# A change to a kernel

A Trainium2 kernel in raw Bass. Each change is traced through the code before it is run; then its result is given, and at the end why.

## The inputs

From the reference program:

~~~python
kernel_name = 'mk_decoder_preln_d2_seqx_r4_0ae1ba'
~~~

The reference program's inputs, by name, type and shape:

~~~text
x: float32 [2, 1024, 256]
ctx_1024: float32 [2, 77, 256]
mask_BxS2_bf0: bool [2, 77]
L0_attn_norm_w: float32 [256]
L0_attn_W_in: float32 [1024, 256]
L0_attn_conv_w: float32 [512, 1, 4]
L0_attn_conv_b: float32 [512]
L0_attn_W_x: float32 [192, 512]
L0_attn_W_dt: float32 [512, 64]
L0_attn_b_dt: float32 [512]
L0_attn_A_log: float32 [512, 64]
L0_attn_Dp: float32 [512]
L0_attn_W_out: float32 [256, 512]
L0_xattn_W_q: float32 [256, 256]
L0_xattn_W_k: float32 [256, 256]
L0_xattn_W_v: float32 [256, 256]
L0_xattn_W_o: float32 [256, 256]
L0_ffn_ln1_w: float32 [256]
L0_ffn_ln1_b: float32 [256]
L0_ffn_ln2_w: float32 [256]
L0_ffn_ln2_b: float32 [256]
L0_ffn_conv_w: float32 [256, 1, 3]
L0_ffn_attn_w: float32 [256, 768]
L0_ffn_proj_w: float32 [256, 256]
L0_ffn_router_w: float32 [256, 4]
L0_ffn_expert_wv: float32 [4, 256, 2048]
L0_ffn_expert_proj: float32 [4, 1024, 256]
L1_attn_w_qkv: float32 [768, 256]
L1_attn_w_proj: float32 [256, 256]
L1_attn_b_proj: float32 [256]
L1_xattn_W: float32 [256, 256]
L1_xattn_b: float32 [256]
L1_ffn_W1: float32 [1024, 256]
L1_ffn_b1: float32 [1024]
L1_ffn_W2: float32 [256, 1024]
L1_ffn_b2: float32 [256]
~~~

## The kernel

This version passes the check below. Parts that the changes do not touch are left out, as marked.

~~~python
from contextlib import ExitStack
import concourse.bass as bass
from concourse import mybir
F32 = mybir.dt.float32
BF16 = mybir.dt.bfloat16
I32 = mybir.dt.int32
ALU = mybir.AluOpType
ACT = mybir.ActivationFunctionType
AX = mybir.AxisListType
P = 128
B, T, D = 2, 1024, 256
N = B * T
C = D // P
W = 512
NCH = N // W
CPB = T // W
DI, DS, DC, DR = 512, 64, 4, 64
CI = DI // P
PAIR = 2
DB = P // PAIR
G, NB = DS // PAIR, DI // DB
QT = W // P
H, DK = 16, 16
S2 = 77
E_, FF = 4, 1024
TAPS = 3
EPS = 1e-5
# ... lines 28 to 33 left out
class Signal:
    def __init__(self, sem):
        self.sem, self.base = sem, 0
    def at(self, k):
        return self.base + k
    def passed(self, k):
        self.base += k
class Core:
    def __init__(self, nc, ctx):
        self.nc, self.ctx, self.signals, self.names = nc, ctx, {}, 0
    def sb(self, name, shape, dt=F32, ctx=None):
        self.names += 1
        return (ctx or self.ctx).enter_context(self.nc.sbuf_tensor(f"{name}_{self.names}", shape, dt))
    def sig(self, name):
        if name not in self.signals:
            self.signals[name] = Signal(self.ctx.enter_context(self.nc.semaphore(name)))
        return self.signals[name]
def spread(ap, k):
    p, n = ap.shape
    return ap.rearrange("p (a n) -> p a n", a=1).broadcast_to([p, k, n])
def load(k, pairs):
    moved = k.sig("moved")
    with k.nc.Block() as block:
        @block.sync
        def _(sp):
            for dst, src in pairs:
# ... lines 60 to 71 stand in the diff
        r0 = k.sb("norm_r0", [P, NCH, W], ctx=ctx)
        r0sq = k.sb("norm_r0sq", [P, NCH, W], ctx=ctx)
        rstd = k.sb("norm_rstd", [P, NCH, W], ctx=ctx)
        first = k.sb("norm_first", [P, 1], ctx=ctx)
        block = ctx.enter_context(nc.Block())
        body = dst if centre else src
        VAR = NCH
        BY_POOL = NCH // 2
        def chunk(t, c):
            return t[:, :, c * W:(c + 1) * W]
        if loads:
            moved = k.sig("moved")
            @block.sync
            def _(sp):
                for to, source in loads:
                    sp.dma_start(to, source).then_inc(moved.sem, 16)
                for to, source in later:
                    sp.dma_start(to, source).then_inc(later_in.sem, 16)
                sp.wait_ge(moved.sem, moved.at(16 * len(loads)))
        @block.tensor
        def _(pe):
            def means(c):
                for b in range(C):
                    mm = pe.matmul(ps[:, c, :], k.inv[:, :], src[:, b, c * W:(c + 1) * W],
                                   start=(b == 0), stop=(b == C - 1))
                mm.then_inc(mean_ready.sem, 1)
            def variances(c):
                pe.wait_ge(squared.sem, squared.at(c + 1))
                for b in range(C):
                    mm = pe.matmul(ps[:, VAR + c, :], k.inv[:, :], sq[:, c, b, :], start=(b == 0), stop=(b == C - 1))
                mm.then_inc(var_ready.sem, 1)
            for c in range(NCH + 1):
                if centre and c < NCH:
# ... lines 105 to 110 stand in the diff
                dve.wait_ge(mean_ready.sem, mean_ready.at(c + 1))
                dve.tensor_tensor(chunk(dst, c), chunk(src, c), spread(ps[:, c, :], C),
                                  ALU.subtract).then_inc(centred.sem, 1)
            def invert(c):
                dve.wait_ge(var_ready.sem, var_ready.at(c + 1))
                dve.wait_ge(root_squared.sem, root_squared.at(c + 1))
                dve.scalar_tensor_tensor(rstd[:, c, :], ps[:, VAR + c, :], float(eps), r0sq[:, c, :],
                                         ALU.add, ALU.mult).then_inc(newton.sem, 1)
                dve.wait_ge(newton.sem, newton.at(c + 1))
                dve.wait_ge(halved.sem, halved.at(c + 1))
                dve.scalar_tensor_tensor(rstd[:, c, :], rstd[:, c, :], 3.0, r0[:, c, :], ALU.subtract, ALU.mult)\
                   .then_inc(rstd_ready.sem, 1)
            def scale(c):
                dve.wait_ge(rstd_ready.sem, rstd_ready.at(c + 1))
                dve.tensor_tensor(chunk(dst, c), chunk(body, c), spread(rstd[:, c, :], C),
                                  ALU.mult).then_inc(scaled_dve.sem, 1)
            for c in range(NCH + 2):
                if centre and c < NCH:
                    centre_chunk(c)
                if c >= 2:
# ... lines 131 to 136 stand in the diff
                if centre:
                    act.wait_ge(centred.sem, centred.at(c + 1))
                act.activation(sq[:, c, :, :], chunk(body, c), ACT.Square).then_inc(squared.sem, 1)
            def root(c):
                act.wait_ge(var_ready.sem, var_ready.at(c + 1))
                act.activation(r0[:, c, :], ps[:, VAR + c, :], ACT.Abs_reciprocal_sqrt,
                               bias=k.eps[:, 0:1] if eps == EPS else k.eps[:, 1:2]).then_inc(root_ready.sem, 1)
# ... lines 144 to 147 left out
            def affine_chunk(c):
                if c < BY_POOL:
                    act.wait_ge(scaled.sem, scaled.at(c + 1))
                else:
                    act.wait_ge(scaled_dve.sem, scaled_dve.at(c - BY_POOL + 1))
                for b in range(C):
                    x = dst[:, b, c * W:(c + 1) * W]
                    act.activation(x, x, ACT.Identity, scale=weight[:, b:b + 1],
                                   bias=bias[:, b:b + 1] if bias is not None else 0.0).then_inc(normed.sem, 1)
            act.activation(first[:], k.eps[:, 0:1], ACT.Abs_reciprocal_sqrt).then_inc(root_ready.sem, 1)
            for c in range(NCH + 1):
                if c < NCH:
                    square(c)
                if c:
                    root(c - 1)
# ... lines 163 to 168 stand in the diff
                pool.memset(to, value).then_inc(filled.sem, 1)
                pool.wait_ge(filled.sem, filled.at(n + 1))
            for c in range(BY_POOL):
                pool.wait_ge(rstd_ready.sem, rstd_ready.at(c + 1))
                if not centre:
                    pool.wait_ge(squared.sem, squared.at(c + 1))
                pool.tensor_tensor(chunk(dst, c), chunk(body, c), spread(rstd[:, c, :], C),
                                   ALU.mult).then_inc(scaled.sem, 1)
            pool.wait_ge(scaled.sem, scaled.at(BY_POOL))
        ctx.pop_all().close()
    if centre:
        mean_ready.passed(NCH)
        centred.passed(NCH)
    for s in (squared, var_ready, root_squared, newton, halved, rstd_ready):
        s.passed(NCH)
    root_ready.passed(NCH + 1)
    scaled.passed(BY_POOL)
    scaled_dve.passed(NCH - BY_POOL)
    if affine:
        normed.passed(NCH * C)
# ... lines 189 to 198 stand in the diff
        self.attended, self.pairs, self.fetches = attended, pairs, fetches
def project(k, tiles, banks=8, pending=None, beside=()):
    nc, ps = k.nc, k.ps
    own = len(tiles)
    if pending:
        tiles = tiles + pending.tiles
    summed = k.sig("summed")
    taken = {"act": k.sig("taken_act"), "dve": k.sig("taken_dve")}
    followed, went_by = k.sig("followed"), k.sig("went_by")
    done = {"act": 0, "dve": 0}
    count = []
    for t in tiles:
        done[t.engine] += 1
        count.append(done[t.engine])
    with nc.Block() as block:
        @block.tensor
        def _(pe):
            for n, t in enumerate(tiles):
                if n >= banks:
                    old = tiles[n - banks]
                    pe.wait_ge(taken[old.engine].sem, taken[old.engine].at(count[n - banks]))
                if n >= own:
                    pe.wait_ge(pending.attended.sem, pending.attended.at(2 * pending.needs[n - own]))
                for i, (lhs, rhs) in enumerate(t.products):
                    mm = pe.matmul(ps[0:t.rows, n % banks, 0:t.cols], lhs, rhs, start=(i == 0),
                                   stop=(i == len(t.products) - 1))
                mm.then_inc(summed.sem, 1)
        def take_all(eng, name):
            for n, t in enumerate(tiles):
                if pending and name == "dve" and n == min(own, banks):
                    pending.normalise(eng)
                if t.engine == name:
                    eng.wait_ge(summed.sem, summed.at(n + 1))
                    t.take(eng, ps[0:t.rows, n % banks, 0:t.cols]).then_inc(taken[name].sem, 1)
                    if t.then:
                        eng.wait_ge(taken[name].sem, taken[name].at(count[n]))
                        t.then(eng).then_inc(followed.sem, 1)
        @block.scalar
        def _(act):
            take_all(act, "act")
        @block.vector
        def _(dve):
            for n, step in enumerate(beside):
# ... lines 242 to 247 stand in the diff
            def _(sp):
                pending.fetch(sp)
    summed.passed(len(tiles))
    went_by.passed(len(beside))
    followed.passed(sum(1 for t in tiles if t.then))
    for name in taken:
        taken[name].passed(done[name])
# ... lines 255 to 259 left out
def copy_to(dst, func=ACT.Copy, scale=1.0):
    return lambda eng, bank: eng.activation(dst, bank, func, scale=scale)
def dve_copy_to(dst):
    return lambda eng, bank: eng.tensor_copy(dst, bank)
def steps(k, name, ops):
    chain = k.sig(name)
    with k.nc.Block() as block:
        def run(eng, mine):
            for n, (who, call) in enumerate(ops):
                if who == mine:
                    if n:
                        eng.wait_ge(chain.sem, chain.at(n))
                    call(eng).then_inc(chain.sem, 1)
            eng.wait_ge(chain.sem, chain.at(len(ops)))
        @block.vector
        def _(dve):
            run(dve, "dve")
        @block.scalar
        def _(act):
            run(act, "act")
        @block.gpsimd
        def _(pool):
            run(pool, "pool")
    chain.passed(len(ops))
# ... lines 284 to 298 left out
def mamba(k, a):
    X = k.X
    with ExitStack() as ctx:
        room = [k.sb(n, [P, QT, NB, PAIR, DB], ctx=ctx) for n in ("dbu_even", "dbu_odd")]
        flat = [r[:, :, :, :, :].rearrange("p a b c d -> p (a b c d)") for r in room]
        XN = flat[0].rearrange("p (c n) -> p c n", c=C)
# ... lines 305 to 310 left out
        norm(k, X, XN, loads=weights + [(w_out[:], a["w_out"]), (vec[:], a["mamba_vec"]), (A[:], a["a_log"]),
                                        (rms_w[:], a["rms_w"])])
        add_into(k, X, XN)
        norm(k, XN, XN, centre=False, eps=EPS_F32, weight=rms_w)
# ... lines 315 to 319 left out
    at = [sum(sizes[:n]) for n in range(4)]
# ... lines 321 to 324 left out
def mamba_batch(k, b, a, room, flat, w, w_out, vec, A, diag, ctx):
    X = k.X
# ... lines 327 to 342 left out
    tiles = []
    for h in range(CPB):
        for m in range(C):
            prods = [(w_out[:, c, m * P:(m + 1) * P], zs[:, c, h * W:(h + 1) * W]) for c in range(CI)]
# ... lines 347 to 349 left out
def scan_inputs(k, b, flat, xn, w, vec, A, diag, zs, du_t, b_t, near, first_dbu, ctx):
    nc, ps = k.nc, k.ps
# ... lines 352 to 361 left out
    summed, taken, taken_dve = k.sig("summed"), k.sig("taken_act"), k.sig("taken_dve")
# ... lines 363 to 377 left out
        return tile[0] == "C" or tile[0] == "du" and tile[1] == 1
# ... lines 379 to 381 left out
    def bank(tile):
        return ps[:, index[tile] % 8, :]
    def softplus(dve, h):
        cols = slice(h * W, (h + 1) * W)
        x, e = delta[:, :, cols], e_[:, h]
        n = h * SOFT
        for f, (_, b) in enumerate(LOG1P_PAIRS):
# ... lines 389 to 391 left out
            dve.scalar_tensor_tensor(poly[:], square[:, (h * PAIRS + f) % ROOM], b, poly[:] if f else e,
                                     ALU.add, ALU.mult).then_inc(soft.sem, 1)
        dve.wait_ge(soft.sem, soft.at(n + PAIRS))
        dve.scalar_tensor_tensor(poly[:], e, LOG1P_REAL, poly[:], ALU.add, ALU.mult).then_inc(soft.sem, 1)
        dve.wait_ge(soft.sem, soft.at(n + PAIRS + 1))
        dve.wait_ge(taken.sem, taken.at(take_no["delta", h, CI - 1]))
        dve.scalar_tensor_tensor(x, poly[:], LOG1P_LEAD, x, ALU.mult, ALU.add).then_inc(soft.sem, 1)
        dve.wait_ge(soft.sem, soft.at(n + PAIRS + 2))
        dve.wait_ge(u_stored.sem, u_stored.at(16 * (h + 1)))
        dve.tensor_tensor(u[:, :, cols], x, u[:, :, cols], ALU.mult).then_inc(soft.sem, 1)
    with nc.Block() as block:
        @block.tensor
        def _(pe):
            if b:
                pe.wait_ge(again.sem, again.at(16 * 4))
            for n, (kind, h, m) in enumerate(order):
                if n >= 8:
                    old = order[n - 8]
                    sem = taken_dve if by_dve(old) else taken
                    pe.wait_ge(sem.sem, sem.at(take_no[old]))
# ... lines 412 to 417 left out
                elif kind == "delta":
                    if m == 0:
                        pe.wait_ge(taken.sem, taken.at(take_no["low", h, 0]))
# ... lines 421 to 430 left out
                else:
                    o, rows = (DR + DS, DS) if kind == "C" else (0, P)
# ... lines 433 to 437 left out
                mm.then_inc(summed.sem, 1)
        @block.scalar
        def _(act):
            def take(kind, h, m, dst, func, source=None, **kw):
                tile = (kind, h, m)
                act.wait_ge(summed.sem, summed.at(index[tile] + 1))
                act.activation(dst, bank(tile) if source is None else source, func, **kw).then_inc(taken.sem, 1)
# ... lines 445 to 455 left out
            def magnitude_of(h):
                for m in range(CI):
                    act.wait_ge(summed.sem, summed.at(index["delta", h, m] + 1))
# ... lines 459 to 463 left out
            def silu_u(h):
                for m in range(CI):
                    act.wait_ge(convolved.sem, convolved.at(h * CI + m + 1))
                    x = u[:, m, h * W:(h + 1) * W]
                    act.activation(x, x, ACT.Silu, bias=vec[:, m, DC:DC + 1]).then_inc(u_ready.sem, 1)
# ... lines 469 to 480 left out
            def first_products():
# ... lines 482 to 485 left out
                for t in range(QT):
                    act.wait_ge(taken.sem, taken.at(take_no["du", 0, t]))
# ... lines 488 to 513 left out
        def _(dve):
            def convolve(h):
                for m in range(CI):
                    x = u[:, m, h * W:(h + 1) * W]
                    dve.wait_ge(taken.sem, taken.at(take_no["xm", h, m]))
# ... lines 519 to 525 left out
            def take(tile, dst, rows=P):
                dve.wait_ge(summed.sem, summed.at(index[tile] + 1))
                dve.tensor_copy(dst, bank(tile)[0:rows, :]).then_inc(taken_dve.sem, 1)
# ... lines 529 to 538 left out
        def _(pool):
            if b == 0:
# ... lines 541 to 544 left out
                pool.tensor_scalar(A[:], A[:], -1.0, None, ALU.mult).then_inc(prepared.sem, 1)
# ... lines 546 to 559 left out
                sp.wait_ge(taken_dve.sem, taken_dve.at(take_no["C", h, 0]))
# ... lines 561 to 601 left out
def spread_delta(k, sp, b, h, to, here):
    rows = k.d_rows[b].rearrange("(b d) t -> d b t", d=DB)
    for n in range(PAIR):
        sp.dma_start(to[n * DB:(n + 1) * DB, :, :], rows[:, :, h * W:(h + 1) * W]).then_inc(here.sem, 16)
def scan(k, b, A, room, du_t, b_t, near, diag, zs, reload, ctx):
    nc, ps = k.nc, k.ps
# ... lines 608 to 621 left out
    weighed, summed, carried = k.sig("weighed"), k.sig("states_summed"), k.sig("carried")
# ... lines 623 to 626 left out
    def count(signal, q, i, per, n):
        return i * per + signal.at(q * LOOPS * per + n)
    def at(i, n):
        return slice(i + n, i + n + 1) if isinstance(i, int) else bass.ds(i + n, 1)
# ... lines 631 to 636 left out
    def product(q, i, g, n, t):
# ... lines 638 to 641 left out
        chunk = q * QT + t
        return (room[(g + 1) % 2][:, t, :, n, :], du_t[:, chunk, :].rearrange("p (b d) -> p b d", d=DB),
                b_t[:, chunk, at(i * (GB * PAIR), (g + 1) * PAIR + n)])
    with nc.Block() as block:
# ... lines 646 to 734 left out
        def _(pe):
# ... lines 736 to 754 left out
            def sums(q, i, quad):
# ... lines 756 to 760 left out
                mm.then_inc(summed.sem, 1)
# ... lines 762 to 787 left out
class Job:
    def __init__(self, q, kk, v, out):
        self.q, self.kk, self.v, self.out = q, kk, v, out
def attention(k, jobs, nk, causal, recip, lag, wo, ctx):
    nc, ps = k.nc, k.ps
# ... lines 793 to 796 left out
    for job in jobs:
        job.qx = k.sb("qx", [P, 2, C, T], ctx=ctx)
        job.kx = k.sb("kx", [P, 2, C, nk], ctx=ctx)
        job.vh = k.sb("vh", [P, GROUPS, 4, KT, 2 * DK], ctx=ctx)
# ... lines 801 to 809 left out
    def fetch_sums(queue, here, pair):
        e, qc, c = places[pair]
        cols = slice(qc * W, (qc + 1) * W)
        parts = k.o_rows[e, c, :, :, cols].rearrange("(j w) r t -> w j r t", w=2)
        queue.dma_start(jobs[e].q[:, c, cols], parts[0]).then_inc(here.sem, 16)
        queue.dma_start(recip[:, pair % SLOTS, :], parts[1]).then_inc(here.sem, 16)
    def normalise(dve, pair):
# ... lines 817 to 825 left out
        dve.tensor_tensor(x, x, inverse, ALU.mult).then_inc(attended.sem, 1)
    steps_of, ends = [], []
    for job in jobs:
# ... lines 829 to 837 left out
    with ExitStack() as c2:
# ... lines 839 to 841 left out
        def _(pe):
            def scores(s):
                job, qc, group, t, first, _, _ = steps_of[s]
# ... lines 845 to 848 left out
                for j in range(4):
                    m = 2 * s + j // 2
                    rows = slice(32 * j, 32 * j + 32)
# ... lines 852 to 860 left out
            def sums(s):
                job, qc, group, t, first, opens, closes = steps_of[s]
# ... lines 863 to 923 left out
    tiles, needs = [], []
    for e, job in enumerate(jobs):
        for h in range(CPB):
            for m in range(C):
                prods = [(wo[:, c, m * P:(m + 1) * P], job.q[:, c, h * W:(h + 1) * W]) for c in range(C)]
# ... lines 929 to 933 left out
def maxima(k, jobs, nk, causal, prob, ctx):
    nc, ps = k.nc, k.ps
# ... lines 936 to 942 left out
    NJ = len(jobs)
    fills = []
# ... lines 945 to 954 left out
    with ExitStack() as c2:
        negmax = k.sb("negmax", [P, NJ, TILES, H], ctx=c2)
        far = k.sb("negmax_far", [P, NJ, TILES, H], ctx=c2)
        rows = k.sb("max_rows", [H, NJ, T], ctx=c2)
        block = c2.enter_context(nc.Block())
        @block.scalar
        def _(act):
            for job in jobs:
                act.activation(job.qx[:, 0], job.q, ACT.Copy, scale=k.heads[:, 0:1]).then_inc(masked_act.sem, 1)
                act.activation(job.kx[:, 0], job.kk, ACT.Identity, scale=k.heads[:, 2:3],
                               bias=k.heads[:, 4:5]).then_inc(masked_act.sem, 1)
        @block.gpsimd
        def _(pool):
            pool.wait_ge(masked_act.sem, masked_act.at(2 * NJ))
            pool.wait_ge(masked_dve.sem, masked_dve.at(2 * NJ))
            for e, job in enumerate(jobs):
                pool.memset(job.vh[:], 1.0).then_inc(v_spread.sem, 1)
# ... lines 972 to 1009 left out
        def _(dve):
            for job in jobs:
                dve.tensor_scalar(job.qx[:, 1], job.q, k.heads[:, 1:2], None, ALU.mult).then_inc(masked_dve.sem, 1)
# ... lines 1013 to 1027 left out
            dve.tensor_copy(rows[:].rearrange("p e t -> p (e t)"),
                            ps[0:H, 0:NJ * CPB, :].rearrange("p a b -> p (a b)")).then_inc(copied.sem, 1)
        @block.sync
        def _(sp):
            sp.wait_ge(copied.sem, copied.at(1))
            for e, job in enumerate(jobs):
                for group in range(H // 4):
                    c, par = divmod(group, 2)
                    first = 16 * (1 - par)
                    sp.dma_start(job.qx[first:P:32, par, c, :], rows[4 * group:4 * group + 4, e, :])\
# ... lines 1038 to 1046 left out
    turned.passed(1)
    copied.passed(1)
    max_in.passed(16 * NJ * H // 4)
def add_bank(x):
    return lambda eng, bank: eng.tensor_tensor(x, x, bank, ALU.add)
def cross(k, a):
    X = k.X
    with ExitStack() as ctx:
# ... lines 1055 to 1061 stand in the diff
            kk = k.sb("kk", [P, C, S2], ctx=ctx)
            v = k.sb("v", [P, 1, D], ctx=ctx)
# ... lines 1064 to 1079 stand in the diff
    X = k.X
    with ExitStack() as ctx:
        H2 = k.sb("H2", [P, C, N], ctx=ctx)
        vec = k.sb("ffn_vec", [P, C, 4 + TAPS], ctx=ctx)
        with ExitStack() as c1:
            norm(k, X, H2, loads=[(vec[:], a["ffn_vec"])])
            HN = k.sb("HN", [P, C, N], ctx=c1)
            w = k.sb("w_attn", [P, C, 5 * D], ctx=c1)
            wo = k.sb("w_proj", [P, C, D], ctx=c1)
            rope = k.sb("rope", [P, 2, T], ctx=c1)
            norm(k, H2, HN, weight=vec[:, :, 0], bias=vec[:, :, 1],
                 loads=[(w[:], a["ffn_attn"]), (wo[:], a["ffn_proj"]), (rope[:], a["rope"])])
            qs = [k.sb("q", [P, C, T], ctx=c1) for b in range(B)]
            recip = k.sb("recip", [P, 2, W], ctx=c1)
            pending = None
            for b in range(B):
                with ExitStack() as c2:
                    pending = causal_batch(k, b, HN, H2, vec, w, wo, rope, qs[b], recip, pending, c2)
            project(k, [], pending=pending)
        experts(k, a, H2, vec)
def causal_batch(k, b, HN, H2, vec, w, wo, rope, q, recip, pending, ctx):
    kk = k.sb("kk", [P, C, T], ctx=ctx)
    v = k.sb("v", [P, T // P, D], ctx=ctx)
    with ExitStack() as c2:
# ... lines 1104 to 1106 left out
        for c in range(C):
            x = HN[:, c, b * T:(b + 1) * T]
            ops.append(("dve", lambda e, c=c, x=x: e.tensor_scalar(hc[:, c, :], x, vec[:, c, 6:7], None, ALU.mult)))
# ... lines 1110 to 1112 left out
        steps(k, "chain", ops)
        tiles = []
        for h in range(CPB):
            cols = slice(h * W, (h + 1) * W)
            for n, (dst, table, into) in enumerate(((q, 0, None), (turned[:, 0], 1, q), (kk, 0, None),
                                                    (turned[:, 1], 1, kk))):
                for m in range(C):
                    prods = [(w[:, c, n * D + m * P:n * D + (m + 1) * P], hc[:, c, cols]) for c in range(C)]
                    x, y = dst[:, m, cols], into[:, m, cols] if into else None
                    tiles.append(Tile(prods, "dve", lambda e, bank, x=x, table=table, cols=cols:
                                      e.tensor_tensor(x, bank, rope[:, table, cols], ALU.mult),
                                      then=(lambda e, x=x, y=y: e.tensor_tensor(y, y, x, ALU.add)) if into else None))
            for t in range(4 * h, 4 * h + 4):
                prods = [(hc[:, c, t * P:(t + 1) * P], w[:, c, 4 * D:5 * D]) for c in range(C)]
                tiles.append(Tile(prods, "act", copy_to(v[:, t, :]), cols=D))
        project(k, tiles, pending=pending)
    return attention(k, [Job(q[:], kk[:], v, H2[:, :, b * T:(b + 1) * T])], T, True, recip, 3, wo, ctx)
def experts(k, a, H2, vec):
    nc, ps, X = k.nc, k.ps, k.X
    FT = FF // P
    TT = N // P
    NT = TT + E_ - 1
    with ExitStack() as ctx:
# ... lines 1136 to 1138 left out
        rows = k.sb("rows", [P, TT, D], ctx=ctx)
        wr = k.sb("w_router", [P, C, E_], ctx=ctx)
        before = k.sb("before", [P, P], ctx=ctx)
# ... lines 1142 to 1146 left out
        norm(k, H2, HN, weight=vec[:, :, 2], bias=vec[:, :, 3],
             loads=[(wr[:], a["router"]), (before[:], a["before"]), (counts[:], a["tile_counts"]),
                    (xs, k.zeros[:].rearrange("p (a d) -> p a d", a=1).broadcast_to([P, NT, D]))],
             later=[(wv[:], a["expert_wv"]), (wp[:], a["expert_proj"])], later_in=weights_in)
# ... lines 1151 to 1182 left out
def sort_tokens(k, X, H2, HN, wr, before, counts, rows, slot, expert):
    nc, ps = k.nc, k.ps
    TT = N // P
    NT = TT + E_ - 1
    with ExitStack() as ctx:
# ... lines 1188 to 1190 left out
        ones = k.sb("ones", [P, P], ctx=ctx)
# ... lines 1192 to 1205 left out
        with nc.Block() as block:
            @block.tensor
            def _(pe):
# ... lines 1209 to 1226 left out
                pe.matmul(ps[:, 1, TT * E_:2 * TT * E_], ones[:], flat, start=True, stop=True).then_inc(counted.sem, 1)
# ... lines 1228 to 1234 left out
            def _(pool):
                pool.tensor_tensor(X[:], X[:], H2[:], ALU.add).then_inc(added.sem, 1)
                pool.wait_ge(added.sem, added.at(1))
            @block.vector
            def _(dve):
# ... lines 1240 to 1247 left out
                dve.memset(ones[:], 1.0).then_inc(sorting.sem, 1)
# ... lines 1249 to 1285 left out
class Beat:
    def __init__(self, i, c):
        self.i, self.c = i, c
    def times(self, per, extra=0):
        return per * self.c + extra if self.i is None else self.i * (2 * per) + (per * self.c + extra)
    def wait(self, eng, signal, per, extra):
        if self.i is not None or per * self.c + extra > 0:
            eng.wait_ge(signal.sem, self.times(per, signal.base + extra))
    def next(self, n=1):
        return Beat(self.i, self.c + n)
def run_tiles(k, wv, wp, rows, slot, expert, weights_in, NT, ctx):
    nc, ps = k.nc, k.ps
    FT = FF // P
# ... lines 1299 to 1324 left out
    with nc.Block() as block:
        @block.gpsimd
        def _(pool):
            for t in range(N // P):
                pool.indirect_dma_start(k.xs, bass.IndirectOffsetOnAxis(ap=slot[:, t:t + 1], axis=0),
                                        rows[:, t, :], None).then_inc(scattered.sem, 16)
        @block.sync
        def _(sp):
# ... lines 1333 to 1340 left out
            sp.wait_ge(scattered.sem, scattered.at(16 * (N // P)))
# ... lines 1342 to 1434 left out
        def _(dve):
            def body(tile, p):
                for h in range(2):
                    tile.wait(dve, gated, 2, h + 1)
                    tile.wait(dve, hid_turned, 2, h - 1)
                    dve.tensor_tensor(hid[:, h, :], gate[:, h, :], ps[:, 2 * h + 1, :], ALU.mult)\
# ... lines 1441 to 1443 left out
                    dve.tensor_scalar(hid_t[:, h, :, :], ps[:, HID + h, :].rearrange("p (f n) -> p f n", f=HT),
                                      1.0, None, ALU.mult).then_inc(hid_copied.sem, 1)
            all_tiles(dve, body)
    scattered.passed(16 * (N // P))
# ... lines 1448 to 1452 left out
    for s in (pair, gated, hidden, hid_turned, hid_copied, down):
        s.passed(2 * NT)
def linear(k, a):
    nc, ps, X = k.nc, k.ps, k.X
    with ExitStack() as ctx:
        XN = k.sb("XN", [P, C, N], ctx=ctx)
        w = k.sb("w_qkv", [P, C, 3 * D], ctx=ctx)
# ... lines 1460 to 1488 stand in the diff
                tok = range(b * T // P, (b + 1) * T // P)
                kc = slice(c * P, (c + 1) * P)
                for dst, right in ((ctxw, [vt[:, t, kc] for t in tok]), (ksw, [ones[:] for t in tok])):
                    tiles.append(Tile([(kt[:, t, kc], r) for t, r in zip(tok, right)], "dve",
                                      lambda e, bank, dst=dst, b=b, c=c: e.tensor_tensor(dst[:, b, c, :], bank, same[:],
                                                                                         ALU.mult), cols=P))
        project(k, tiles)
# ... lines 1496 to 1498 left out
        summed, root, root_sq = k.sig("lin_summed"), k.sig("lin_root"), k.sig("lin_root_sq")
        newton, attended = k.sig("lin_newton"), k.sig("lin_attended")
# ... lines 1501 to 1503 left out
        with nc.Block() as block:
            @block.tensor
            def _(pe):
                def products(n):
                    h, c = divmod(n, C)
                    cols = slice(h * W, (h + 1) * W)
                    if n >= 2:
                        pe.wait_ge(attended.sem, attended.at(n - 1))
                    pe.matmul(ps[:, Z + n % 2, :], ksw[:, h // CPB, c, :], q[:, c, cols], start=True, stop=True)
                    pe.matmul(ps[:, SUM + n % 2, :], ctxw[:, h // CPB, c, :], q[:, c, cols], start=True, stop=True)\
                      .then_inc(summed.sem, 1)
# ... lines 1515 to 1529 left out
            def _(act):
                for n in range(NT):
                    act.wait_ge(summed.sem, summed.at(n + 1))
                    if n >= 2:
                        act.wait_ge(attended.sem, attended.at(n - 1))
                    act.activation(r0[:, n % 2, :], ps[:, Z + n % 2, :], ACT.Abs_reciprocal_sqrt,
                                   bias=k.eps[:, 1:2]).then_inc(root.sem, 1)
# ... lines 1537 to 1539 left out
            def _(dve):
                def attend(n):
# ... lines 1542 to 1544 left out
                    dve.scalar_tensor_tensor(x, ps[:, Z + n % 2, :], EPS_F32, r, ALU.add, ALU.mult).then_inc(newton.sem, 1)
                    dve.wait_ge(newton.sem, newton.at(2 * n + 1))
                    dve.scalar_tensor_tensor(x, x, 2.0, r, ALU.subtract, ALU.mult).then_inc(newton.sem, 1)
                    dve.wait_ge(newton.sem, newton.at(2 * n + 2))
                    dve.scalar_tensor_tensor(o[:, c, h * W:(h + 1) * W], x, -1.0, ps[:, SUM + n % 2, :],
                                             ALU.mult, ALU.mult).then_inc(attended.sem, 1)
                def add(h):
                    for m in range(C):
                        x = X[:, m, h * W:(h + 1) * W]
                        dve.wait_ge(projected.sem, projected.at(h * C + m + 1))
                        dve.scalar_tensor_tensor(x, ps[:, OUT + (h % 2) * C + m, :], bias[:, m:m + 1], x,
# ... lines 1556 to 1561 left out
        for s in (summed, root, root_sq, attended, projected, added):
            s.passed(NT)
        newton.passed(2 * NT)
def cross_one(k, a):
    nc, ps, X = k.nc, k.ps, k.X
    G = W // P
    with ExitStack() as ctx:
        XN = k.sb("XN", [P, C, N], ctx=ctx)
        w = k.sb("w_one", [P, C, D], ctx=ctx)
        bias = k.sb("one_bias", [P, C], ctx=ctx)
        cx = k.sb("cx", [P, C, B * S2], ctx=ctx)
        ct = k.sb("ct", [P, B, D], ctx=ctx)
# ... lines 1574 to 1595 stand in the diff
        tiles = []
        for h in range(NCH):
            b = h // CPB
            for g in range(G):
                t = h * G + g
# ... lines 1601 to 1607 stand in the diff
        steps(k, "chain", [("dve", lambda e: e.tensor_reduce(tflat, flat, AX.X, ALU.max)),
                           ("dve", lambda e: e.tensor_tensor(flat, flat, tb, ALU.subtract)),
                           ("act", lambda e: e.activation(flat, flat, ACT.Exp)),
                           ("dve", lambda e: e.tensor_reduce(tflat, flat, AX.X, ALU.add)),
                           ("dve", lambda e: e.reciprocal(tflat, tflat)),
                           ("dve", lambda e: e.tensor_tensor(flat, flat, tb, ALU.mult)),
                           ("dve", lambda e: e.memset(pt[:], 0.0))])
        turned, copied = k.sig("turned"), k.sig("pt_copied")
        with nc.Block() as block:
            @block.tensor
            def _(pe):
                for h in range(NCH):
                    for g in range(G):
                        mm = pe.transpose(ps[0:S2, h, g * P:(g + 1) * P], sc[:, h, g, :], k.ident[:])
                    mm.then_inc(turned.sem, 1)
            @block.scalar
            def _(act):
                for h in range(NCH):
                    act.wait_ge(turned.sem, turned.at(h + 1))
                    act.activation(pt[0:S2, h, :], ps[0:S2, h, :], ACT.Copy).then_inc(copied.sem, 1)
        turned.passed(NCH)
        copied.passed(NCH)
        tiles = []
        for h in range(NCH):
            for m in range(C):
                tiles.append(Tile([(ct[:, h // CPB, m * P:(m + 1) * P], pt[:, h, :])], "dve",
                                  add_bank(X[:, m, h * W:(h + 1) * W])))
        project(k, tiles)
# ... lines 1636 to 1642 left out
def feed_forward(k, a):
    X = k.X
    FT = FF // P
    with ExitStack() as ctx:
        XN = k.sb("XN", [P, C, N], ctx=ctx)
# ... lines 1648 to 1651 left out
        norm(k, X, XN, loads=[(w1[:], a["ff_w1"]), (w2[:], a["ff_w2"]), (b1[:], a["ff_b1"]), (b2[:], a["ff_b2"])])
# ... lines 1653 to 1655 left out
        steps(k, "chain", [("dve", lambda e: e.tensor_reduce(s[:, 0:1], w1[:], AX.X, ALU.add, apply_absolute_value=True)),
                           ("dve", lambda e: e.tensor_reduce(s[:, 1:2], w2[:], AX.X, ALU.add, apply_absolute_value=True))])
        project(k, [Tile([(k.inv[:], s[:])], "dve", lambda e, bank: e.tensor_scalar(
            r[:], bank, D / (D * FF), 1e-8, ALU.mult, ALU.max), cols=2)])
        steps(k, "chain", [("dve", lambda e: e.reciprocal(r[:], r[:]))]
              + [("dve", step) for step in ternary_steps(w1[:], r[:, 0:1], room[:])])
        hid = k.sb("ff_hid", [P, FT, N], ctx=ctx)
        tiles = []
        for h in range(NCH):
            cols = slice(h * W, (h + 1) * W)
            for f in range(FT):
                prods = [(w1[:, c * FF + f * P:c * FF + (f + 1) * P], XN[:, c, cols]) for c in range(C)]
                tiles.append(Tile(prods, "act", lambda e, bank, f=f, cols=cols: e.activation(
                    hid[:, f, cols], bank, ACT.Gelu, bias=b1[:, f:f + 1])))
        project(k, tiles, beside=ternary_steps(w2[:], r[:, 1:2], room[:]))
        tiles = []
        for h in range(NCH):
            cols = slice(h * W, (h + 1) * W)
            for m in range(C):
                prods = [(w2[:, f * D + m * P:f * D + (m + 1) * P], hid[:, f, cols]) for f in range(FT)]
# ... lines 1676 to 1679 left out
def build(nc, a, out, stages=None):
    ctx = ExitStack()
    with ctx:
        k = Core(nc, ctx)
        k.ps = ctx.enter_context(nc.psum_tensor("ps", [P, 8, W], F32))
        k.X = k.sb("X", [P, C, N])
# ... lines 1686 to 1688 left out
        k.eps = k.sb("eps", [P, 2])
        k.roots = k.sb("roots", [P, len(LOG1P_PAIRS)])
        k.c_rows = nc.dram_tensor("c_rows", (B, DS, T), F32).ap()
        k.d_rows = nc.dram_tensor("d_rows", (B, DI, T), F32).ap()
# ... lines 1693 to 1705 left out
            steps(k, "chain", [
                ("dve", lambda e: e.memset(k.inv[:], 1.0 / D)),
                ("dve", lambda e: e.memset(k.zeros[:], 0.0)),
                ("dve", lambda e: e.memset(k.eps[:, 0:1], EPS)),
                ("dve", lambda e: e.memset(k.eps[:, 1:2], EPS_F32)),
            ] + [
# ... lines 1712 to 1806 left out
~~~

## The check

Each version is built for the chip and then run in the instruction-level simulator with its race detector on. The run must end, and the outputs must be finite and agree with the reference within bounds. A version can fail by a data race, a semaphore race, a deadlock, NaN or inf, wrong values, a read of memory that it has not written, or a refusal by the build. The simulator fills memory that was never written with NaN and refuses most reads of bytes that still belong to an earlier tile.

## Change 1, to the kernel above

~~~diff
--- before.py
+++ after.py
@@ -60,12 +60,14 @@
                 sp.dma_start(dst, src).then_inc(moved.sem, 16)
             sp.wait_ge(moved.sem, moved.at(16 * len(pairs)))
     moved.passed(16 * len(pairs))
-def norm(k, src, dst, centre=True, eps=EPS, weight=None, bias=None, loads=(), later=(), later_in=None, fills=()):
+def norm(k, src, dst, centre=True, eps=EPS, weight=None, bias=None, loads=(), later=(), later_in=None, fills=(),
+         tiles=()):
     nc, ps = k.nc, k.ps
     mean_ready, centred, squared = k.sig("mean_ready"), k.sig("centred"), k.sig("squared")
     var_ready, root_ready, root_squared = k.sig("var_ready"), k.sig("root_ready"), k.sig("root_squared")
     newton, halved, rstd_ready = k.sig("newton"), k.sig("halved"), k.sig("rstd_ready")
     scaled, scaled_dve, normed, filled = k.sig("scaled"), k.sig("scaled_dve"), k.sig("normed"), k.sig("filled")
+    summed, taken, done, count = k.sig("summed"), signals_taken(k), *takes_of(tiles)
     affine = weight is not None
     with ExitStack() as ctx:
         sq = k.sb("norm_sq", [P, NCH, C, W], ctx=ctx)
@@ -105,6 +107,25 @@
                     means(c)
                 if c:
                     variances(c - 1)
+            if tiles:
+                pe.wait_ge(moved.sem, moved.at(16 * len(loads)))
+            for n, t in enumerate(tiles):
+                if n < NCH:
+                    if centre:
+                        pe.wait_ge(centred.sem, centred.at(n + 1))
+                elif n < 2 * NCH:
+                    pe.wait_ge(newton.sem, newton.at(n - NCH + 1))
+                else:
+                    old = n - 2 * NCH
+                    pe.wait_ge(taken[tiles[old].engine].sem, taken[tiles[old].engine].at(count[old]))
+                if t.chunk is not None:
+                    if affine:
+                        pe.wait_ge(normed.sem, normed.at((t.chunk + 1) * C))
+                    elif t.chunk < BY_POOL:
+                        pe.wait_ge(scaled.sem, scaled.at(t.chunk + 1))
+                    else:
+                        pe.wait_ge(scaled_dve.sem, scaled_dve.at(t.chunk - BY_POOL + 1))
+                multiply(pe, ps, t, n % 8).then_inc(summed.sem, 1)
         @block.vector
         def _(dve):
             def centre_chunk(c):
@@ -131,6 +152,7 @@
                     invert(c - 2)
                     if c - 2 >= BY_POOL:
                         scale(c - 2)
+            take_tiles(dve, "dve", k, tiles, count)
         @block.scalar
         def _(act):
             def square(c):
@@ -163,6 +185,7 @@
             if affine:
                 for c in range(NCH):
                     affine_chunk(c)
+            take_tiles(act, "act", k, tiles, count)
         @block.gpsimd
         def _(pool):
             for n, (to, value) in enumerate(fills):
@@ -189,10 +212,32 @@
     if loads:
         moved.passed(16 * len(loads))
     filled.passed(len(fills))
+    summed.passed(len(tiles))
+    for name in taken:
+        taken[name].passed(done[name])
 class Tile:
-    def __init__(self, products, engine, take, rows=P, cols=W, then=None):
+    def __init__(self, products, engine, take, rows=P, cols=W, then=None, chunk=None):
         self.products, self.engine, self.take, self.rows, self.cols = products, engine, take, rows, cols
-        self.then = then
+        self.then, self.chunk = then, chunk
+def signals_taken(k):
+    return {"act": k.sig("taken_act"), "dve": k.sig("taken_dve")}
+def takes_of(tiles):
+    done = {"act": 0, "dve": 0}
+    count = []
+    for t in tiles:
+        done[t.engine] += 1
+        count.append(done[t.engine])
+    return done, count
+def multiply(pe, ps, t, bank):
+    for i, (lhs, rhs) in enumerate(t.products):
+        mm = pe.matmul(ps[0:t.rows, bank, 0:t.cols], lhs, rhs, start=(i == 0), stop=(i == len(t.products) - 1))
+    return mm
+def take_tiles(eng, name, k, tiles, count):
+    summed, taken = k.sig("summed"), k.sig("taken_" + name)
+    for n, t in enumerate(tiles):
+        if t.engine == name:
+            eng.wait_ge(summed.sem, summed.at(n + 1))
+            t.take(eng, k.ps[0:t.rows, n % 8, 0:t.cols]).then_inc(taken.sem, 1)
 class Pending:
     def __init__(self, fetch, normalise, tiles, needs, attended, pairs, fetches):
         self.fetch, self.normalise, self.tiles, self.needs = fetch, normalise, tiles, needs
@@ -242,6 +287,8 @@
                 if n:
                     dve.wait_ge(went_by.sem, went_by.at(n))
                 step(dve).then_inc(went_by.sem, 1)
+            if beside:
+                dve.wait_ge(went_by.sem, went_by.at(len(beside)))
             take_all(dve, "dve")
         if pending:
             @block.sync
@@ -1055,7 +1102,6 @@
         XN = k.sb("XN", [P, C, N], ctx=ctx)
         w = [k.sb(n, [P, C, D], ctx=ctx) for n in ("wq", "wk", "wv", "wo")]
         cx = k.sb("cx", [P, C, B * S2], ctx=ctx)
-        norm(k, X, XN, loads=[(cx[:], a["ctx"])] + [(t[:], a["cross_" + n]) for t, n in zip(w, "qkvo")])
         recip = k.sb("recip", [P, B * CPB * C, W], ctx=ctx)
         jobs, tiles = [], []
         for b in range(B):
@@ -1064,16 +1110,18 @@
             jobs.append(Job(k.sb("q", [P, C, T], ctx=ctx)[:], kk[:], v, X[:, :, b * T:(b + 1) * T]))
         steps(k, "chain", [("dve", lambda e, job=job: e.memset(job.v[:], 0.0)) for job in jobs])
         for b, job in enumerate(jobs):
+            for h in range(CPB):
+                for m in range(C):
+                    prods = [(w[0][:, c, m * P:(m + 1) * P], XN[:, c, b * T + h * W:b * T + (h + 1) * W])
+                             for c in range(C)]
+                    tiles.append(Tile(prods, "act", copy_to(job.q[:, m, h * W:(h + 1) * W]), chunk=b * CPB + h))
+        for b, job in enumerate(jobs):
             for m in range(C):
-                cols = slice(m * P, (m + 1) * P)
-                for h in range(CPB):
-                    prods = [(w[0][:, c, cols], XN[:, c, b * T + h * W:b * T + (h + 1) * W]) for c in range(C)]
-                    tiles.append(Tile(prods, "act", copy_to(job.q[:, m, h * W:(h + 1) * W])))
-                prods = [(w[1][:, c, cols], cx[:, c, b * S2:(b + 1) * S2]) for c in range(C)]
+                prods = [(w[1][:, c, m * P:(m + 1) * P], cx[:, c, b * S2:(b + 1) * S2]) for c in range(C)]
                 tiles.append(Tile(prods, "dve", dve_copy_to(job.kk[:, m, :]), cols=S2))
             prods = [(cx[:, c, b * S2:(b + 1) * S2], w[2][:, c, :]) for c in range(C)]
             tiles.append(Tile(prods, "dve", dve_copy_to(job.v[0:S2, 0, :]), rows=S2, cols=D))
-        project(k, tiles)
+        norm(k, X, XN, loads=[(cx[:], a["ctx"])] + [(t[:], a["cross_" + n]) for t, n in zip(w, "qkvo")], tiles=tiles)
         pending = attention(k, jobs, S2, False, recip, 9, w[3], ctx)
         project(k, [], pending=pending)
 def decoder(k, a):
@@ -1460,29 +1508,27 @@
         wo = k.sb("w_lproj", [P, C, D], ctx=ctx)
         bias = k.sb("lbias", [P, C], ctx=ctx)
         same = k.sb("same_head", [P, P], ctx=ctx)
-        norm(k, X, XN, loads=[(w[:], a["lin_qkv"]), (wo[:], a["lin_proj"]), (bias[:], a["lin_bias"]),
-                              (same[:], a["same_head"])])
         q = k.sb("lq", [P, C, N], ctx=ctx)
         o = k.sb("lo", [P, C, N], ctx=ctx)
         kt = k.sb("lk", [P, N // P, D + 1], ctx=ctx)
         vt = k.sb("lv", [P, N // P, D], ctx=ctx)
+        ones = k.sb("lones", [P, P], ctx=ctx)
+        steps(k, "chain", [("dve", lambda e: e.memset(ones[:], 1.0))])
         tiles = []
-        for t in range(N // P):
-            prods = [(XN[:, c, t * P:(t + 1) * P], w[:, c, D:3 * D]) for c in range(C)]
-            tiles.append(Tile(prods, "act", lambda e, bank, t=t: e.activation(kt[:, t, 0:D], bank[:, 0:D], ACT.Relu)))
-            tiles.append(Tile([(XN[:, c, t * P:(t + 1) * P], w[:, c, 2 * D:3 * D]) for c in range(C)], "dve",
-                              dve_copy_to(vt[:, t, :]), cols=D))
-            tiles[-2].cols = D
-            tiles[-2].products = [(l, r[:, 0:D]) for l, r in prods]
         for h in range(NCH):
+            for t in range(h * W // P, (h + 1) * W // P):
+                x = [XN[:, c, t * P:(t + 1) * P] for c in range(C)]
+                tiles.append(Tile([(x[c], w[:, c, D:2 * D]) for c in range(C)], "act",
+                                  copy_to(kt[:, t, 0:D], ACT.Relu), cols=D, chunk=h))
+                tiles.append(Tile([(x[c], w[:, c, 2 * D:3 * D]) for c in range(C)], "dve",
+                                  dve_copy_to(vt[:, t, :]), cols=D, chunk=h))
             for m in range(C):
                 prods = [(w[:, c, m * P:(m + 1) * P], XN[:, c, h * W:(h + 1) * W]) for c in range(C)]
-                tiles.append(Tile(prods, "act", copy_to(q[:, m, h * W:(h + 1) * W], ACT.Relu)))
-        project(k, tiles)
+                tiles.append(Tile(prods, "act", copy_to(q[:, m, h * W:(h + 1) * W], ACT.Relu), chunk=h))
+        norm(k, X, XN, loads=[(w[:], a["lin_qkv"]), (wo[:], a["lin_proj"]), (bias[:], a["lin_bias"]),
+                              (same[:], a["same_head"])], tiles=tiles)
         ctxw = k.sb("ctxw", [P, B, C, P], ctx=ctx)
         ksw = k.sb("ksw", [P, B, C, P], ctx=ctx)
-        ones = k.sb("lones", [P, P], ctx=ctx)
-        steps(k, "chain", [("dve", lambda e: e.memset(ones[:], 1.0))])
         tiles = []
         for b in range(B):
             for c in range(C):
@@ -1574,22 +1620,20 @@
         mask_in = k.sb("mask_in", [P, B, S2], I32, ctx=ctx)
         mask = k.sb("mask", [P, B, S2], ctx=ctx)
         steps(k, "chain", [("dve", lambda e: e.memset(ct[:], 0.0))])
+        yp = k.sb("yp", [P, C, B * S2], ctx=ctx)
+        xp = k.sb("xp", [P, C, N], ctx=ctx)
+        relu = lambda dst, m: (lambda e, bank: e.activation(dst, bank, ACT.Relu, bias=bias[:, m:m + 1]))
+        tiles = []
+        for h in range(NCH):
+            for m in range(C):
+                prods = [(w[:, c, m * P:(m + 1) * P], XN[:, c, h * W:(h + 1) * W]) for c in range(C)]
+                tiles.append(Tile(prods, "act", relu(xp[:, m, h * W:(h + 1) * W], m), chunk=h))
+        for m in range(C):
+            tiles.append(Tile([(w[:, c, m * P:(m + 1) * P], cx[:, c, :]) for c in range(C)], "act",
+                              relu(yp[:, m, :], m), cols=B * S2))
         norm(k, X, XN, loads=[(w[:], a["one_w"]), (bias[:], a["one_bias"]), (cx[:], a["ctx"]),
                               (ct[0:S2, :, :], a["ctx_rows"])]
-             + [(mask_in[:, b, :], a["mask"][b:b + 1, :].broadcast_to([P, S2])) for b in range(B)])
-        yp = k.sb("yp", [P, C, B * S2], ctx=ctx)
-        xp = k.sb("xp", [P, C, N], ctx=ctx)
-        steps(k, "chain", [("dve", lambda e: e.tensor_copy(mask[:], mask_in[:])),
-                           ("dve", lambda e: e.tensor_scalar(mask[:], mask[:], -3e38, 10.0, ALU.mult, ALU.mult))])
-        tiles = []
-        for m in range(C):
-            relu = lambda dst, m: (lambda e, bank: e.activation(dst, bank, ACT.Relu, bias=bias[:, m:m + 1]))
-            tiles.append(Tile([(w[:, c, m * P:(m + 1) * P], cx[:, c, :]) for c in range(C)], "act",
-                              relu(yp[:, m, :], m), cols=B * S2))
-            for h in range(NCH):
-                prods = [(w[:, c, m * P:(m + 1) * P], XN[:, c, h * W:(h + 1) * W]) for c in range(C)]
-                tiles.append(Tile(prods, "act", relu(xp[:, m, h * W:(h + 1) * W], m)))
-        project(k, tiles)
+             + [(mask_in[:, b, :], a["mask"][b:b + 1, :].broadcast_to([P, S2])) for b in range(B)], tiles=tiles)
         sc = k.sb("sc", [P, NCH, G, S2], ctx=ctx)
         top = k.sb("top", [P, NCH, G], ctx=ctx)
         pt = k.sb("pt", [P, NCH, W], ctx=ctx)
@@ -1601,7 +1645,8 @@
                 prods = [(xp[:, c, t * P:(t + 1) * P], yp[:, c, b * S2:(b + 1) * S2]) for c in range(C)]
                 tiles.append(Tile(prods, "dve", lambda e, bank, b=b, h=h, g=g: e.tensor_tensor(
                     sc[:, h, g, :], bank, mask[:, b, :], ALU.add), cols=S2))
-        project(k, tiles)
+        project(k, tiles, beside=[lambda e: e.tensor_copy(mask[:], mask_in[:]),
+                                  lambda e: e.tensor_scalar(mask[:], mask[:], -3e38, 10.0, ALU.mult, ALU.mult)])
         flat = sc[:].rearrange("p h g s -> p (h g) s")
         tflat = top[:].rearrange("p h g -> p (h g)")
         tb = top[:].rearrange("p h (g a) -> p (h g) a", a=1).broadcast_to([P, NCH * G, S2])
~~~

### Trace

1. The diff in its order, without judgement.
- `norm` signature: gains `tiles=()`, and binds `summed`, `taken`, `done`, `count`.
- `norm`, PE: after the mean and variance loop, waits on `moved`, then per tile a bank wait, a chunk wait and `multiply` into `ps` bank `n % 8`.
- `norm`, DVE and ACT: `take_tiles` at the end of each stream.
- `norm` end: `summed.passed(len(tiles))` and `passed` for both `taken_*`.
- `Tile`: new field `chunk`. New helpers `signals_taken`, `takes_of`, `multiply`, `take_tiles`.
- `project`: a wait on `went_by` after the `beside` steps.
- `cross`: `norm` moves below the allocations and takes 14 tiles. Its `project` goes.
- `linear`: same fusion with 40 tiles, and `ones` is set earlier.
- `cross_one`: same fusion with 10 tiles. The mask arithmetic moves to `beside` of the next `project`.

2. Names and Python. `..., signals_taken(k), *takes_of(tiles)` yields four values for four names. `moved` is bound only under `if loads:`, and the PE stream uses it only under `if tiles:`. All three callers with tiles pass loads, so it is bound. The local `t` in the PE stream is a `Tile`; `chunk(t, c)` is a separate function and `t.chunk` an attribute, so there is no clash. `take_tiles` ignores `then`; does any new tile carry one? No tile in the three callers sets it. Closed.

3. Banks 0 to 3. The means fill `ps[:, c, :]`, and DVE reads them in `chunk(dst, c), chunk(src, c), spread(ps[:, c, :], C)` with `.then_inc(centred.sem, 1)`. Tile 0 waits `centred.at(1)` and tile 3 `centred.at(4)`. All three callers use the default `centre=True`. The increment sits on the reading instruction itself, so the read is over. Earlier writes of that bank come from PE, whose matmuls start and complete in program order (the Trainium skill, "TensorE: Matmul & The Clock Gate").

4. Banks 4 to 7. Each has two readers: ACT `root(c)` with `root_ready`, and DVE `invert(c)`, whose first instruction increments `newton`. Tile 4 waits `newton.at(1)`, tile 7 `newton.at(4)`. Is `newton` once per chunk? The second instruction of `invert` increments `rstd_ready`, so yes, and `newton.passed(NCH)` agrees. Does the wait cover the ACT read too? DVE first waits `root_squared.at(c + 1)`, and that increment follows a square of `r0`, which `root(c)` wrote. The lines that make the square are left out. By the printed names and data flow it must follow the `root_ready` of that chunk, as `r0[:, c, :]` is its input. The chain is ACT root, root_squared, newton, PE.

5. Banks from tile 8 on. `old = n - 8`, waiting on the taker of that tile at `count[old]`.
- `cross`: tiles 0 to 7 are ACT, counts 1 to 8. Tiles 8 to 13 are DVE (two `kk` and one `v` per batch) in banks 0 to 5, waiting `taken_act` 1 to 6.
- `linear`: per h there are 8 alternating ACT and DVE tiles and then 2 ACT. Tile 8 (q) waits tile 0, ACT count 1. Tile 9 waits tile 1, DVE count 1. Tile 20, the first of h=2, waits tile 12: in the second group tile 10 is ACT, 11 DVE, 12 ACT. ACT counts up to 12 are 0,2,4,6,8,9,10,12, so the count is 8. Tile 39 waits tile 31, DVE: 4 per earlier group over three groups gives 12, plus one is 13.
- `cross_one`: tiles 8 and 9 wait ACT 1 and 2.

Each take reads `n % 8`, as `multiply` writes. A bank has one group at a time, opened with `start=(i == 0)`, so the bank-wide clear of `has_written` in the Trainium skill's page "PSUM — Partial Sum Buffer" touches no open group.

6. Chunk waits. None of the three passes `weight`, so `affine` is false. Chunks 0 and 1 wait `scaled.at(1)` and `scaled.at(2)`: Pool runs `for c in range(BY_POOL)` with BY_POOL = 2. Chunks 2 and 3 wait `scaled_dve.at(1)` and `.at(2)`: DVE runs `scale` for `c - 2 >= BY_POOL`, that is chunks 2 and 3 in order. In `cross`, `chunk=b * CPB + h` with columns `b * T + h * W`: b=1, h=0 gives chunk 2 and column 1024 = 2·512. In `linear`, t from 4h to 4h+3 lies in columns 512h to 512h+511. In `cross_one`, the columns are `h * W`. Could a later writer still alter a chunk after its scale? No; scaling is its last write when `affine` is false. Other chunks occupy disjoint columns.

7. Untagged tiles and loaded operands. `kk`, `v` and `yp` tiles read `cx` and `w` only. PE has waited `moved.at(16 * len(loads))`, the full sum for all listed DMAs, which can only be reached when each has given its 16. The ACT read of `bias` in `relu` follows `summed`, which follows that PE wait. The next use of `moved` lies beyond the block.

8. Deadlock? In `norm`, DVE does all centring, inverting and scaling before `take_tiles`; ACT does all squares and roots before it; PE does all means and variances before its first tile. Pool waits only on `rstd_ready` in this case. So every wait of the norm part is met without any tile. Tile n then needs only the take of tile n-8, and each taker goes in ascending n. No cycle forms. The takes read only their bank, and in `cross_one` `bias`, and write no norm scratch.

9. Counts carried over. `summed` grows by `len(tiles)`; in `linear`, `taken_act` by 24 and `taken_dve` by 16, sum 40. The `passed` calls come after `ctx.pop_all().close()`, so `at` in the block still uses the old base. With `tiles=()` all additions are zero, so other norms keep their values. `summed` and `taken_*` each have one incrementing engine in the block, so no wait has two sources.

10. Moved initialisation. `cross`: `job.v` is cleared in a `steps` block that waits for its whole chain before `norm`, and the take rewrites only rows 0 to 76. `linear`: `ones` is set in such a block before its use in the later tiles. `kt` is written in columns 0 to 255, and the printed readers take `kc` inside 256. `ct` is cleared before its DMA.

11. `beside` in `cross_one`. Step 0 writes `mask` from `mask_in`, loaded in `norm`. Step 1 waits `went_by.at(1)` and updates it. The new wait `at(2)` precedes the takes, which read `mask[:, b, :]`. The added wait is needed: the same-engine read-after-write warning in the Trainium skill's "VectorE: DVE Perf Modes" applies, and this line answers it. `went_by.passed(2)` matches.

12. Space. Norm scratch is 16384 + 3·8192 + 4 = 40964 bytes per partition, now on top of more buffers. `linear` is the largest: XN, q, o and vt 4·16384, kt 16448, w 6144, wo 2048, same and ones 1024, bias 8, in all 91208. With X 16384 the total is 148556, far below about 208 KiB even with the small constants. `cross` has about 61856 of its own. Fits.

13. Operand legality. Takes are ACT or DVE reads of PSUM into SBUF; Pool touches none. Products have at most 512 fp32 columns. `copy_to(..., ACT.Relu)` on `bank` of 256 columns matches `kt[:, t, 0:D]`; `yp` has 154 columns on both sides.

14. Weighing. No fault was found. The riskiest new access is the matmul of tiles 4 to 7 into the variance banks, which ACT and DVE both read; `pe.wait_ge(newton.sem, newton.at(n - NCH + 1))` closes it, through DVE's `root_squared` wait. The remaining doubt is in the left-out lines that make `root_squared`. The forecast is that the version passes.

Verdict before the run: it passes the check (chance of passing: 92 in 100).

### Result

The version passed the check. It also gave the right result on a Trainium2 chip.

## Why change 1 passed

A near version failed with a data race:

~~~text
RaceCondition: Single-core race (core 0)
READ(mask_192) without proper synchronization with prior op WRITE(mask_192) which is DVE instruction #1696, but this READ is only synchronized with DVE instructions through #1695.
Prior Instruction I-17976 : DVE TensorScalarPtr wait:S[went_by]>=1 out=[dt.float32@mask_192_set:[[154, 128], [1, 154]]] in=[dt.float32@mask_192_set:[[154, 128], [1, 154]], -300000000000000000000000000000000000000, 10] op0=AluOpType.mult reverse0=False op1=AluOpType.mult reverse1=False apply_transpose=False is_tensor_scalar_addr=False is_scalar_tensor_tensor=False is_tensor_tensor_scan=False negate_second_output=False  update:S[went_by]++1
[cut]
~~~

From that version to this one:

~~~diff
--- before.py
+++ after.py
@@ -288,4 +288,6 @@
                     dve.wait_ge(went_by.sem, went_by.at(n))
                 step(dve).then_inc(went_by.sem, 1)
+            if beside:
+                dve.wait_ge(went_by.sem, went_by.at(len(beside)))
             take_all(dve, "dve")
         if pending:
~~~

The tightest spot is `mask` in `cross_one`. The earlier `steps` block ended with `eng.wait_ge(chain.sem, chain.at(len(ops)))`, so `mask` was complete before any later block. Change 1 moves the two mask operations into `beside` of the `project` whose DVE takes read `mask[:, b, :]`. The loop waits only between steps: step 1 waits `went_by.at(1)`, and nothing there waits for step 1 itself. In the first eight takes the wait on `summed` speaks only for PE.

The near version lacks `dve.wait_ge(went_by.sem, went_by.at(len(beside)))`. Its message names the pair: the write of `mask_192` by DVE instruction #1696, I-17976, the scaling with `wait:S[went_by]>=1`, and a read synchronised only through #1695. Here `len(beside)` is 2, so the added wait covers that write. The rule is in the Trainium skill's "VectorE: DVE Perf Modes": a same-engine read-after-write is not made safe by queue order. The message enforces the same rule.

The fused tiles hold separately. Banks 0 to 3 wait on `centred`, banks 4 to 7 on `newton`, and later tiles on the take of tile n-8. Each chunk waits on `scaled` or `scaled_dve`, and operands on the full `moved` count.

The trace in hindsight. The forecast was right. Step 11 decides it: it names the read of `mask[:, b, :]`, the needed `at(2)` and the same-engine rule, which the near run bears out. Step 14 nevertheless ranks the variance banks as riskiest and does not name `mask`.

Step 8 is false in "Pool waits only on `rstd_ready` in this case": Pool also executes `pool.wait_ge(scaled.sem, scaled.at(BY_POOL))`. Pool's own increments meet that wait, so the absence of a cycle stands.

Step 4 rests on left-out lines for the square that raises `root_squared`; the pass, in the simulator's race check, settles that doubt for the simulator. The bank counts in step 5 and the sums 148556 and 61856 in step 12 recount correctly.

To carry over. When setup arithmetic moves from a block that waits for its whole chain into the same engine's stream as its readers, check for a wait on the last step's completion, beyond the waits between steps.
